# Constant ones rows of the two key stacks: from ScalarE copies to broadcast DMAs on the sync queue

A Trainium2 kernel in raw Bass, reviewed for correctness before it was run.

## The reference

~~~python
import numpy as np
import jax
import jax.numpy as jnp
def _softmax(x, axis=-1):
    return jax.nn.softmax(x, axis=axis)
def _gelu(x):
    return jax.nn.gelu(x, approximate=True)
def _silu(x):
    return jax.nn.silu(x)
def _sigmoid(x):
    return jax.nn.sigmoid(x)
def _layernorm(x, axis=-1, eps=1e-05):
    m = jnp.mean(x, axis=axis, keepdims=True)
    v = jnp.var(x, axis=axis, keepdims=True)
    return (x - m) / jnp.sqrt(v + eps)
def _scatter_add(tgt, idx, src, axis=0):
    return tgt.at[idx].add(src)
def _segment_sum(src, seg, n):
    return jax.ops.segment_sum(src, seg, n)
kernel_name = 'mk_macaron_d1_jaxref_r4_edfe48'
def setup_inputs(seed: int=0):
    np.random.seed(seed)
    _w = jnp.asarray
    def _L0_attn_setup():
        import jax, jax.numpy as jnp
        import numpy as np
        B, T, D = (2, 512, 256)
        H = 16
        HD = D // H
        WINDOW = 128
        N_GLOBAL = 1
        SCALE = 1.0 / np.sqrt(HD)
        def _attend_mask(T):
            idx = jnp.arange(T)
            dist = jnp.abs(idx[:, None] - idx[None, :])
            attend = dist <= WINDOW
            glb = idx < N_GLOBAL
            attend = attend | glb[:, None] | glb[None, :]
            return attend
        key = jax.random.key(seed)
        ks = jax.random.split(key, 5)
        scale_w = 1.0 / np.sqrt(D)
        return {'x': jax.random.normal(ks[0], (B, T, D), dtype=jnp.float32), 'Wq': jax.random.normal(ks[1], (D, D), dtype=jnp.float32) * scale_w, 'Wk': jax.random.normal(ks[2], (D, D), dtype=jnp.float32) * scale_w, 'Wv': jax.random.normal(ks[3], (D, D), dtype=jnp.float32) * scale_w, 'Wo': jax.random.normal(ks[4], (D, D), dtype=jnp.float32) * scale_w}
    _L0_attn_in = _L0_attn_setup()
    def _L0_ffn_setup():
        import jax, jax.numpy as jnp
        import numpy as np
        CAPACITY_FACTOR = 1.25
        key = jax.random.key(seed)
        ks = jax.random.split(key, 6)
        B, S, H, E = (4, 1024, 256, 8)
        scale = 1.0 / np.sqrt(H)
        return {'tokens': jax.random.normal(ks[0], (B, S, H), dtype=jnp.float32), 'gate_w': jax.random.normal(ks[1], (E, H), dtype=jnp.float32) * scale, 'w1': jax.random.normal(ks[2], (E, H, H), dtype=jnp.float32) * scale, 'b1': jax.random.normal(ks[3], (E, H), dtype=jnp.float32) * 0.01, 'w2': jax.random.normal(ks[4], (E, H, H), dtype=jnp.float32) * scale, 'b2': jax.random.normal(ks[5], (E, H), dtype=jnp.float32) * 0.01}
    _L0_ffn_in = _L0_ffn_setup()
    _d = {'L0_attn_x': _L0_attn_in['x'], 'L0_attn_Wq': _L0_attn_in['Wq'], 'L0_attn_Wk': _L0_attn_in['Wk'], 'L0_attn_Wv': _L0_attn_in['Wv'], 'L0_attn_Wo': _L0_attn_in['Wo'], 'L0_ffn_gate_w': _L0_ffn_in['gate_w'], 'L0_ffn_w1': _L0_ffn_in['w1'], 'L0_ffn_b1': _L0_ffn_in['b1'], 'L0_ffn_w2': _L0_ffn_in['w2'], 'L0_ffn_b2': _L0_ffn_in['b2']}
    _x0 = _d['L0_attn_x']
    _d['L0_attn_x'] = jax.random.normal(jax.random.fold_in(jax.random.key(seed), 1), (4, 2048, 256), dtype=_x0.dtype)
    del _x0
    return _d
def reference(L0_attn_x, L0_attn_Wq, L0_attn_Wk, L0_attn_Wv, L0_attn_Wo, L0_ffn_gate_w, L0_ffn_w1, L0_ffn_b1, L0_ffn_w2, L0_ffn_b2):
    def _L0_attn_ref(x, Wq, Wk, Wv, Wo):
        import jax, jax.numpy as jnp
        import numpy as np
        B, T, D = (2, 512, 256)
        H = 16
        HD = D // H
        WINDOW = 128
        N_GLOBAL = 1
        SCALE = 1.0 / np.sqrt(HD)
        def _attend_mask(T):
            idx = jnp.arange(T)
            dist = jnp.abs(idx[:, None] - idx[None, :])
            attend = dist <= WINDOW
            glb = idx < N_GLOBAL
            attend = attend | glb[:, None] | glb[None, :]
            return attend
        Bb, Tt, Dd = x.shape
        q = (x @ Wq.T).reshape(Bb, Tt, H, HD).transpose(0, 2, 1, 3)
        k = (x @ Wk.T).reshape(Bb, Tt, H, HD).transpose(0, 2, 1, 3)
        v = (x @ Wv.T).reshape(Bb, Tt, H, HD).transpose(0, 2, 1, 3)
        attend = _attend_mask(Tt)
        logits = jnp.einsum('bhqd,bhkd->bhqk', q, k) * SCALE
        logits = jnp.where(attend[None, None, :, :], logits, -jnp.inf)
        weights = jax.nn.softmax(logits, axis=-1)
        weights = jnp.nan_to_num(weights)
        out = jnp.einsum('bhqk,bhkd->bhqd', weights, v)
        out = out.transpose(0, 2, 1, 3).reshape(Bb, Tt, Dd)
        return out @ Wo.T
    def _L0_ffn_ref(tokens, gate_w, w1, b1, w2, b2):
        import jax, jax.numpy as jnp
        import numpy as np
        CAPACITY_FACTOR = 1.25
        B, S, H = tokens.shape
        E = gate_w.shape[0]
        N = B * S
        cap = int(CAPACITY_FACTOR * N / E)
        x = tokens.reshape(N, H)
        probs = jax.nn.softmax(x @ gate_w.T, axis=-1)
        top2_w, top2_idx = jax.lax.top_k(probs, 2)
        a_e = top2_idx.reshape(-1)
        a_w = top2_w.reshape(-1)
        tok_id = jnp.arange(2 * N) // 2
        counts = jnp.bincount(a_e, length=E)
        keep = counts <= cap
        valid = keep[a_e]
        onehot = jax.nn.one_hot(a_e, E, dtype=jnp.int32)
        pos = jnp.take_along_axis(jnp.cumsum(onehot, axis=0) - 1, a_e[:, None], axis=1)[:, 0]
        p = jnp.where(valid, jnp.minimum(pos, cap - 1), cap)
        x_a = x[tok_id]
        buf = jnp.zeros((E, cap + 1, H), dtype=x.dtype).at[a_e, p].set(x_a)
        h = jax.nn.silu(jnp.einsum('ech,efh->ecf', buf, w1) + b1[:, None, :])
        y = jnp.einsum('ecf,egf->ecg', h, w2) + b2[:, None, :]
        contrib = y[a_e, p] * (a_w * valid.astype(x.dtype))[:, None]
        out = contrib.reshape(N, 2, H).sum(axis=1)
        return out.reshape(B, S, H)
    x = L0_attn_x
    x = x + 0.5 * _L0_ffn_ref(_layernorm(x, axis=-1), L0_ffn_gate_w, L0_ffn_w1, L0_ffn_b1, L0_ffn_w2, L0_ffn_b2)
    x = x + _L0_attn_ref(_layernorm(x, axis=-1), L0_attn_Wq, L0_attn_Wk, L0_attn_Wv, L0_attn_Wo)
    x = x + 0.5 * _L0_ffn_ref(_layernorm(x, axis=-1), L0_ffn_gate_w, L0_ffn_w1, L0_ffn_b1, L0_ffn_w2, L0_ffn_b2)
    return x
_drawn_inputs = setup_inputs
def setup_inputs(seed=0):
    import zlib
    import numpy as np
    out = dict(_drawn_inputs(seed))
    spreads = {}
    factors = {}
    for name, (base, spread) in spreads.items():
        noise = np.random.default_rng([zlib.crc32(name.encode()), seed]).standard_normal(out[name].shape)
        drawn = base * np.exp(spread * noise) if base else spread * noise
        out[name] = jnp.asarray(drawn.astype(out[name].dtype))
    for name, factor in factors.items():
        out[name] = (out[name] * factor).astype(out[name].dtype)
    return out
~~~

## The kernel before

This version passed the check below.

Parts that the change does not touch are left out, as marked.

~~~python
import concourse.bass as bass
from concourse import mybir
from contextlib import ExitStack
FP32 = mybir.dt.float32
BF16 = mybir.dt.bfloat16
I32 = mybir.dt.int32
ALU = mybir.AluOpType
ACT = mybir.ActivationFunctionType
AX = mybir.AxisListType
B, T, D = 4, 2048, 256
H, HD = 16, 16
E = 8
N = B * T
CAPACITY = int(1.25 * N / E)
EPS = 1e-5
LOGIT_SCALE = 0.25
WINDOW = 128
P = 128
NT = T // P
KC = D // P
HG = 4
NG = H // HG
SP = 32
VW = HD + 1
WIN = 2 * WINDOW + SP
TERMS = 6
KROWS = HD * TERMS
SROWS = KROWS + 3
MASKED = -1.0e30
C_IDENT = 0
C_BAND = C_IDENT + P
C_PICK = C_BAND + 3 * WIN
C_DIAG = C_PICK + NG * SP
C_RANK = C_DIAG + H * VW
C_LOWEST = C_RANK + E
C_END = C_LOWEST + 1
def build(nc, x, wqk, wback, wv, wo, gate, w1, b1, w2, b2, consts, x1, out):
    ctx = ExitStack()
    with ctx:
        def sb(name, shape, dt=FP32):
            return ctx.enter_context(nc.sbuf_tensor(name, shape, dt))
        q_stack = [sb(f"q_stack{i}", [P, HG, T], BF16) for i in range(2)]
        k_stack = [sb(f"k_stack{i}", [P, HG, T + 2 * WINDOW], BF16) for i in range(2)]
        xnT = sb("xnT", [P, KC, T])
        v_sb = sb("v_sb", [P, NT, (H + 1) * VW])
# ... lines 46 to 50 left out
        gate_sum = sb("gate_sum", [P, E])
        std_first = sb("std_first", [P, 2, NT])
        neg_mean = sb("neg_mean", [P, 2, NT])
        mean_move = sb("mean_move", [P, 4])
        late_move = sb("late_move", [P, 4, E])
        attnT = sb("attnT", [P, 2, KC, 2 * P])
        pieces = [sb(f"pieces{i}", [P, 3, 512], BF16) for i in range(2)]
        rest = sb("rest", [P, 512])
        wqk_sb = sb("wqk_sb", [P, NG, KC, P])
        wback_sb = sb("wback_sb", [P, NG, D])
        wv_sb = sb("wv_sb", [P, KC, D + HD])
        wo_sb = sb("wo_sb", [P, KC, D + E])
        gate_sb = sb("gate_sb", [P, KC, E])
        con = sb("con", [P, C_END])
        ones = sb("ones", [P, P])
        neg_half = sb("neg_half", [P, 4])
        v0_all = sb("v0_all", [P, H * VW])
        o_raw = sb("o_raw", [P, 4 * P])
        glob_term = sb("glob_term", [P, 4, HG, VW])
        recip = sb("recip", [P, 4, HG])
        s0T = sb("s0T", [P, NT, H])
        row_max = sb("row_max", [P, 2, HG, NT])
        p0_arg = sb("p0_arg", [P, NT, HG])
        p0 = sb("p0", [P, 2, NT, HG])
        neg_max = [sb(f"neg_max{i}", [NT * HG, P], BF16) for i in range(3)]
        all_logits = sb("all_logits", [P, 2 * B * NT, E])
        logits = [all_logits[:, i * B * NT:(i + 1) * B * NT, :] for i in range(2)]
        stats = sb("stats", [P, 4, 6])
        mean_var = sb("mean_var", [P, 2, 4, 2])
        var_eps = sb("var_eps", [P, 4])
        rstd = sb("rstd", [P, 2, 4])
# ... lines 82 to 97 left out
        masked_o0 = arena[:, 0:H * VW]
        o0_row = arena[0:1, 512:512 + H * VW]
        strip_rows = attnT[:, 0, :, :].rearrange("p k n -> p (k n)")
        wts = rest[:, :].rearrange("p (t e) -> p t e", e=E)
        ident = con[:, C_IDENT:C_IDENT + P]
        take = ident.rearrange("p (h c) -> p h c", c=SP)[:, :, 0:VW]
        band = [con[:, C_BAND + i * WIN:C_BAND + (i + 1) * WIN] for i in range(3)]
        pick = con[:, C_PICK:C_PICK + NG * SP].rearrange("p (g c) -> p g c", g=NG)
        diag = con[:, C_DIAG:C_DIAG + H * VW]
        rank = con[:, C_RANK:C_RANK + E]
        v_heads = v_sb[:, :, :].rearrange("p t (h c) -> p t h c", c=VW)
        v_gates = v_sb[:, :, H * VW:H * VW + E]
        banks = [ctx.enter_context(nc.psum_tensor(f"bank{i}", [P, 512], FP32)) for i in range(8)]
        a_ring, b_ring, o_bank, misc = banks[0:3], banks[3:5], banks[5], banks[6:8]
        names = ["setup_in", "ident_in", "wqk_in", "pick_in", "ones_ready", "wo_in", "half_ready", "x_first0", "x_first1", "x_first2", "x_first3", "x_ring0", "x_ring1", "x_ring2",
                 "wqk_ready", "pads_ready", "k_ones", "v_pads", "wback_in",
                 "stats_ready", "moments_ready", "eps_added", "rstd_ready", "shift_ready", "xn_ready",
                 "base_ready", "logits_in", "move_ready", "moved", "fold_ready",
                 "misc_full0", "misc_full1", "misc_free0", "misc_free1",
                 "peak_ready", "peak0_ready", "sg_ready", "pg_ready", "pg_pads",
                 "row_copied", "row_recip", "row_ready", "first_row", "s0_ready",
                 "piece1_ready", "piece2_ready", "piece3_ready", "stack0", "stack1", "stack2", "stack3",
                 "a_full", "a_free", "key0_ready", "max_piece", "max_rest", "max_stacked", "p0_diff",
                 "p0_arg_ready", "p0_ready", "b_full", "exp_ready", "band_ready", "pv_done", "o_copied",
                 "glob_ready", "o_added", "recip_ready", "stored", "stored0", "stored1", "stored2",
                 "route_step", "route_exp", "counted", "compared", "found",
                 "pe_step", "dve_step", "act_step", "pool_step"]
        sems = {n: ctx.enter_context(nc.semaphore(n)) for n in names}
        nums = [s.num for s in sems.values()]
        assert max(nums) - min(nums) + 1 == len(nums)
        S = sems
        def reset():
            nc.all_engine_barrier(sems_to_clear=range(min(nums), max(nums) + 1))
        def route(logits, flags):
            L = B * NT
# ... lines 133 to 136 left out
            def wide(r):
                return r.unsqueeze(2).to_broadcast([P, L, E])
            rank_all = rank.unsqueeze(1).to_broadcast([P, L, E])
            with nc.Block() as block:
                @block.vector
                def _(dve):
# ... lines 143 to 171 left out
                    step(dve.scalar_tensor_tensor(out=wts[:, :, :], in0=tmp[3], scalar=0.5,
                                                  in1=keep[:, 0:E].unsqueeze(1).to_broadcast([P, L, E]),
                                                  op0=ALU.mult, op1=ALU.mult))
                @block.scalar
# ... lines 176 to 293 left out
        LAG_B, LAG_PV = NT + 4, NT + 7
        LAG_TURN = LAG_PV + 4
        STACK_DMAS = 2 * TERMS
        MAX_STACKED = 16 * 3
        WARM = 36
        BUSY_XT = ((0, 4), (0, 5), (0, 8), (0, 3))
        BUSY_QK = (3, 4, 0, 0)
        BUSY_A = ((0, 0, 0, 1),)
        Q_TERMS = (0, 0, 1, 1, 0, 2)
        K_TERMS = (0, 1, 1, 0, 2, 0)
# ... lines 304 to 311 left out
        QK_AT = (-43, -28, -10, 5, 25, 43, 52, 68, 83, 102, 117, 133, 149, 165, 178, 198)
        QK_APART = (2, 2, 2, 2, 2, 2, 1, 3, 1, 1, 1, 1, 1, 1, 2, 2)
        STACK_LAG = 22
        VALUES_AT = (36, 47, 56, 61, 70, 80, 88, 93)
        VALUES_APART = (2, 1, 1, 2, 2, 1, 1, 0)
        VALUES_AT_OPENING = (36, 47, 56, 61, 71, 80, 88, 94)
        VALUES_APART_OPENING = (1, 1, 1, 2, 2, 1, 1, 0)
        LOGITS_LAG = -2
        FIRST_AT = (-18, -3, 15, 33, 54, 63, 96, 111, 130)
        FIRST_AT_OPENING = (17, 22, 32, 44, 54, 55, 102, 112, 133)
        FIRST_APART = (1, 2, 1, 0, 0, 0, 0, 1, 0)
        EARLY_AT = (-79, -64, -49, -31)
        EARLY = {'LOAD': -20, 'MOMENTS': (1, 3, 5, 7), 'RSTD': 7, 'NORM': (12, 14, 16, 18), 'XT': 19}
        EARLY_AT_OPENING = (-62, -52, -44, -35)
        XT_AT_OPENING = (-40, -31, -24, 6)
        QK_AT_OPENING = (-38, -30, 1, 14, 25, 39, 52, 68, 84, 101, 123, 133, 153, 161, 178, 198)
        OPENING = {'ORDER_HEADS': -55, 'WBACK': -52, 'FOLD': 174, 'K_ONES': 45,
                   'FILL': 20, 'QK_APART': 1, 'STACK': 4, 'STACKS': 12}
        LATE_AT = (99, 115, 131, 146)
        LATE_AT_END = (51, 66, 83, 100)
        LATE = {'LOAD': -6, 'TURN_ATTN': 1, 'PROJECT': ((7, 8, 10, 10), (12, 12, 14, 14)),
                'BASE': 0, 'MOMENTS': (12, 17, 19, 21), 'RSTD': 23, 'STORE': 19}
        OUT_AT = (0, 0, 3, 3, 0, -1, -1, 0, 2, -1, 1, 0, 0, 0, 3, 4)
        OUT = {'TURN': 0, 'ADD': 0, 'RECIP': 1, 'MULT': 1}
        MAX_AT = {'KEY0': -1, 'TURN_MAX': 1, 'MAX': 2, 'PIECES': 3, 'P0': -1, 'EXP0': 6}
        def stages(nb, first):
# ... lines 338 to 340 left out
            def begin(quarter, *event):
                begins.setdefault(quarter, []).append(event)
            def end(quarter, *event):
                ends.setdefault(quarter, []).append(event)
            BATCH, GROUP = 4 * NT * NG, 4 * NT
# ... lines 346 to 380 left out
            for n in range(NG * nb):
                b, g = divmod(n, NG)
                for c in range(4):
                    at, apart = BATCH * b + QK_AT[4 * g + c], QK_APART[4 * g + c]
                    if b == 0:
                        at = QK_AT_OPENING[4 * g + c]
                        apart = apart if n else OPENING["QK_APART"]
                    for part in range(4):
                        begin(at + apart * part, "QK", n, c, part)
                    done = at + 3 * apart + 1
                    opening(done, "PIECE1", n, c)
                    end(done, "REST", n, c)
                    opening(done + 2, "PIECE2", n, c)
                    end(done + 2, "PIECE3", n, c)
                    end(GROUP * n + 16 * c - 44 + STACK_LAG + 1 if b else
                        done + OPENING["STACKS" if n else "STACK"], "STACK", n, c)
                at = GROUP * (n + 1)
                end(at + MAX_AT["KEY0"], "KEY0", n)
                begin(at + MAX_AT["TURN_MAX"], "TURN_MAX", n)
                opening(at + MAX_AT["MAX"], "MAX", n)
# ... lines 401 to 403 left out
                for q in range(4):
                    at = 4 * LAG_TURN + GROUP * n + 16 * q + OUT_AT[4 * g + q]
                    begin(at + OUT["TURN"], "TURN", 4 * n + q)
                    end(at + OUT["ADD"], "OUT_ADD", 4 * n + q)
                    end(at + OUT["RECIP"], "OUT_RECIP", 4 * n + q)
                    end(at + OUT["MULT"], "OUT_MULT", 4 * n + q)
            for b in range(nb):
                for u in range(NT // 2):
                    at, apart = (BATCH * b + VALUES_AT[u], VALUES_APART[u]) if b else \
                        (VALUES_AT_OPENING[u], VALUES_APART_OPENING[u])
                    for part in range(4):
                        t, k = divmod(part, KC)
                        quarter = at + (apart * part if apart else t)
                        begin(quarter, "VALUES", b, 2 * u + t, k)
                        if k == KC - 1:
                            opening(quarter + 1, "VALUES_IN", b, 2 * u + t)
                    if u % 2:
                        end(quarter + LOGITS_LAG, "LOGITS", b, u // 2)
                end(BATCH * b - 40 if b else OPENING["WBACK"], "WBACK", b)
                for stage, at in enumerate(FIRST_AT if b else FIRST_AT_OPENING):
                    at += BATCH * b
                    for part in range(FIRST_PARTS[stage]):
                        begin(at + int(FIRST_APART[stage] * part), "FIRST", b, stage, part)
                    at += int(FIRST_APART[stage] * (FIRST_PARTS[stage] - 1)) + 1
                    opening(at, "FIRST_OUT" if stage == 2 else "FIRST_IN", b, stage)
                    if stage == 2:
                        end(at, "FIRST_IN", b, stage)
            end(OPENING["FILL"], "FILL")
            if first:
                end(OPENING["ORDER_HEADS"], "ORDER_HEADS")
                for i in range(2 * HG):
                    end(OPENING["K_ONES"] + 8 * i, "K_ONES", *divmod(i, HG))
                for half in range(2):
                    begin(OPENING["FOLD"] + 16 * half, "FOLD", half)
                    opening(OPENING["FOLD"] + 16 * half + 1, "FOLD_IN", half)
                at = BATCH * nb + 7
                for op in range(ROUTE_OPS):
                    end(at + 4 * op, "ROUTE", op)
                end(max(at + 4 * ROUTE_OPS, BATCH * nb + 4 * LAG_B) + 4, "COUNT")
            return order, opens, begins, ends
        ROUTE_OPS = 19
        ROUTED = B * NT + (B - 1) * NT
        FIRST_PARTS = (4, 4, 4, 1, 1, 1, 1, 4, 1)
        FILLS = ("XT", "TURN_ATTN", "PROJECT", "QK", "TURN_MAX", "TURN", "VALUES", "FIRST", "FOLD")
        PARTED = ("PROJECT", "QK", "VALUES", "FIRST")
        EMPTIED = {"XT_IN": "XT", "TURN_ATTN_IN": "TURN_ATTN", "PROJECT_IN": "PROJECT", "REST": "QK", "PIECES": "TURN_MAX",
                   "OUT_MULT": "TURN", "VALUES_IN": "VALUES", "FIRST_IN": "FIRST", "FOLD_IN": "FOLD"}
        def schedule(nb, first):
# ... lines 452 to 455 left out
            for k in steps:
# ... lines 457 to 469 left out
                if 0 <= b < items:
                    events.append(("CUT", b))
                q, turn = divmod(k + 3 - LAG_TURN, 4)
                if turn == 0 and 0 <= q < items // 4:
                    events.append(("GLOB", q))
# ... lines 475 to 491 left out
        def attend(nb, dram, batch_at, tiles_at, first):
# ... lines 493 to 554 left out
            with nc.Block() as block:
                @block.sync
                def _(sp):
# ... lines 558 to 574 left out
                    for kind, *n in events:
# ... lines 576 to 589 left out
                        elif kind == "WBACK":
# ... lines 591 to 593 left out
                            for half in range(2):
                                sp.dma_start(wback_sb[64 * half:64 * (half + 1), :, :].rearrange("p g d -> p (g d)"),
                                             wback[64 * half:64 * (half + 1), :, :]
                                             .rearrange("(h d) g n -> d h (g n)", h=HG)).then_inc(S["wback_in"], 16)
                        elif kind == "STACK":
                            g, c = n
# ... lines 600 to 602 left out
                            cols = slice(512 * c, 512 * (c + 1))
                            k_cols = slice(WINDOW + 512 * c, WINDOW + 512 * (c + 1))
                            for piece, ready in enumerate(("piece1_ready", "piece2_ready", "piece3_ready")):
                                sp.wait_ge(S[ready], i + 1)
                                for t in range(TERMS):
                                    at = slice(HD * t, HD * (t + 1))
                                    if Q_TERMS[t] == piece:
                                        sp.dma_start(q_stack[g % 2][at, :, cols], pieces[i % 2][0:64, piece, :])\
                                          .then_inc(stack_sem(i), 16)
                                    if K_TERMS[t] == piece and not (first and g == 0 and t):
                                        sp.dma_start(k_stack[g % 2][at, :, k_cols], pieces[i % 2][64:128, piece, :])\
                                          .then_inc(stack_sem(i), 16)
                        elif kind == "MAX":
                            g, = n
                            sp.wait_ge(*emptied("TURN_MAX", g))
                            for i in range(3):
                                sp.dma_start(q_stack[g % 2][KROWS + i:KROWS + i + 1, :, :], neg_max[i][:, :])\
                                  .then_inc(S["max_stacked"], 16)
                        elif kind == "STORE":
                            i, = n
                            for t in range(4):
                                sp.wait_ge(*emptied("PROJECT", i, t))
                            sp.dma_start(rows(out, i), x_tiles(i)).then_inc(store_of[i][0], 16)
                    for m in range(3):
                        laps = [lap for s, lap in store_of.values() if s is S[f"stored{m}"]]
                        if laps:
                            sp.wait_ge(S[f"stored{m}"], max(laps))
                @block.tensor
                def _(pe):
                    def keep_busy(count):
                        for _ in range(count):
                            pe.matmul(o_bank[:, 0:P], ones[:, :], ones[:, :], start=True, stop=True)
                    if first:
                        pe.wait_ge(S["ones_ready"], 1)
                        keep_busy(WARM)
                        pe.wait_ge(S["ident_in"], 16)
                    for kind, *n in events:
# ... lines 640 to 650 left out
                        elif kind == "FOLD":
# ... lines 652 to 659 left out
                            else:
# ... lines 661 to 667 left out
                                for f in range(KC):
                                    last = pe.matmul(bank_of("FOLD", 1)[:, E * KC:E * (KC + 1)], ones[:, :],
                                                     gate_sb[:, f, :], start=(f == 0), stop=(f == KC - 1))
                            last.then_inc(full_sem("FOLD", half), 1)
# ... lines 672 to 699 left out
                        elif kind == "QK":
                            g, c, part = n
                            half, k = divmod(part, KC)
                            if part == 0:
                                if g == 0 and first:
                                    keep_busy(BUSY_QK[c])
                                if g == 0 and c == 0 and first:
                                    pe.wait_ge(S["wqk_ready"], 1)
                                pe.wait_ge(*emptied("XT", early_index[g // NG, c], 1))
                                claim(pe, "QK", g, c)
# ... lines 710 to 731 left out
                        elif kind == "FIRST":
# ... lines 733 to 744 left out
                            elif stage == 1:
                                if part == 0:
                                    pe.wait_ge(*emptied("FIRST", b, 0))
                                    pe.wait_ge(S["wback_in"], 32 * (b + 1))
                                    claim(pe, "FIRST", b, stage)
                                k, half = divmod(part, 2)
# ... lines 751 to 782 left out
                            elif stage == 6:
                                pe.wait_ge(*emptied("VALUES", b, 0))
                                pe.wait_ge(S["v_pads"], 1)
                                claim(pe, "FIRST", b, stage)
                                last = pe.matmul(m[:, 0:H * VW], ones[0:1, :], v_sb[0:1, 0, 0:H * VW],
                                                 start=True, stop=True)
                            elif stage == 7:
# ... lines 790 to 798 left out
                            elif stage == 8:
                                pe.wait_ge(*emptied("FIRST", b, 7))
                                claim(pe, "FIRST", b, stage)
                                last = pe.matmul(m[0:1, 0:H * VW], ones[:, 0:1], masked_o0,
                                                 start=True, stop=True)
                            if part == FIRST_PARTS[stage] - 1:
                                last.then_inc(full_sem("FIRST", b, stage), 1)
                        elif kind == "A":
                            n, h = n
                            g, t = divmod(n, NT)
                            if first and n < len(BUSY_A):
                                keep_busy(BUSY_A[n][h])
                            if first and n == 0 and h == 0:
                                pe.wait_ge(S["pads_ready"], 1)
                            if h == 0 and t in (0, 3, 7, 11):
                                i = 4 * g + (t + 1) // 4
# ... lines 815 to 818 left out
                            for s in range(4):
                                q = P * t + SP * s
                                last = pe.matmul(a_ring[i % len(a_ring)][SP * s:SP * (s + 1), 0:WIN],
                                                 q_stack[g % 2][0:KROWS, h, q:q + SP],
                                                 k_stack[g % 2][0:KROWS, h, q:q + WIN],
                                                 start=True, stop=True)
                            last.then_inc(S["a_full"], 1)
                        elif kind == "TURN_MAX":
                            g, = n
                            pe.wait_ge(S["key0_ready"], g + 1)
                            claim(pe, "TURN_MAX", g)
                            for s in range(NT * HG // SP):
                                last = pe.matmul(
                                    bank_of("TURN_MAX", g)[SP * s:SP * (s + 1), 0:P],
                                    row_max[:, g % 2, 2 * s:2 * s + 2, :].rearrange("p h t -> p (h t)"), ident,
                                    start=True, stop=True)
                            last.then_inc(full_sem("TURN_MAX", g), 1)
                        elif kind == "B":
                            n, h = n
                            g, j = divmod(n, NT)
                            c0, c1 = window(j)
                            if j == 0 and h == 0:
                                pe.wait_ge(S["max_stacked"], MAX_STACKED * (g + 1))
                                if first and g < 2:
                                    pe.wait_ge(S["k_ones"], HG * (g + 1))
                            i = HG * n + h
                            if i >= len(b_ring):
                                pe.wait_ge(S["exp_ready"], i - len(b_ring) + 1)
                            for s in range(4):
                                start, final = max(c0, SP * s), min(c1, SP * s + WIN)
                                last = pe.matmul(
                                    b_ring[i % len(b_ring)][SP * s:SP * (s + 1), start:final],
                                    k_stack[g % 2][0:SROWS, h, WINDOW + P * j + SP * s:WINDOW + P * j + SP * (s + 1)],
                                    q_stack[g % 2][0:SROWS, h, P * (j - 1) + start:P * (j - 1) + final],
                                    start=True, stop=True)
                            last.then_inc(S["b_full"], 1)
                        elif kind == "PV":
                            n, part = n
                            g, i = divmod(n, NT)
                            j = i - 1 + part
                            if g % NG == 0 and part == 2 or n % (NG * NT) == 0 and part == 1:
# ... lines 860 to 872 left out
                        elif kind == "COUNT":
                            pe.wait_ge(S["exp_ready"], HG * NT * NG * nb)
                            pe.wait_ge(S["route_step"], ROUTE_OPS)
                            for gate in range(2):
                                last = pe.matmul(b_ring[0][0:1, E * gate:E * (gate + 1)], ones[:, 0:1],
                                                 counts[:, gate, :], start=True, stop=True)
                            last.then_inc(S["counted"], 1)
# ... lines 880 to 891 left out
                def _(act):
                    if first:
                        act.wait_ge(S["half_ready"], 1)
                        act.activation(warm[:, :], neg_half[:, 0:1], ACT.Identity)
                        act.wait_ge(S["pads_ready"], 1)
                    for kind, *n in events:
                        if kind == "NORM" and not on_vector(n[0]):
# ... lines 899 to 919 left out
                        elif kind == "XT_IN":
                            i, p = n
                            act.wait_ge(*filled("XT", i, p))
                            act.activation(turned(i)[:, :, 2 * P * p:2 * P * (p + 1)],
                                           bank_of("XT", i, p)[:, :].rearrange("p (k n) -> p k n", k=KC),
                                           ACT.Copy).then_inc(free_sem("XT", i, p), 1)
                        elif kind == "TURN_ATTN_IN" and not drained(kind, n[0]):
                            i, p = n
# ... lines 928 to 931 left out
                            act.activation(attnT[:, p, :, :],
                                           bank_of("TURN_ATTN", i, p)[:, :].rearrange("p (k n) -> p k n", k=KC),
                                           ACT.Copy).then_inc(free_sem("TURN_ATTN", i, p), 1)
                        elif kind == "PIECE1":
                            g, c = n
# ... lines 937 to 939 left out
                            act.wait_ge(*filled("QK", g, c))
                            act.activation(pieces[i % 2][:, 0, :], bank_of("QK", g, c)[:, :], ACT.Copy)\
                               .then_inc(S["piece1_ready"], 1)
                        elif kind == "STACK" and n[0] == 0 and first:
                            _, c = n
                            k_cols = slice(WINDOW + 512 * c, WINDOW + 512 * (c + 1))
                            for piece, ready in enumerate(("piece1_ready", "piece2_ready", "piece3_ready")):
                                act.wait_ge(S[ready], c + 1)
                                for t in range(1, TERMS):
                                    if K_TERMS[t] == piece:
                                        act.dma_start(k_stack[0][HD * t:HD * (t + 1), :, k_cols],
                                                      pieces[c % 2][64:128, piece, :]).then_inc(stack_sem(c), 16)
                        elif kind == "PIECE2":
                            g, c = n
                            i = 4 * g + c
                            act.wait_ge(*emptied("QK", g, c))
                            act.activation(pieces[i % 2][:, 1, :], rest[:, :], ACT.Copy)\
                               .then_inc(S["piece2_ready"], 1)
                        elif kind == "VALUES_IN":
# ... lines 959 to 962 left out
                            act.activation(v_heads[:, t, :, 0:HD],
                                           bank_of("VALUES", b, t)[:, 0:D + HD].rearrange("p (h c) -> p h c", c=HD),
                                           ACT.Copy).then_inc(free_sem("VALUES", b, t), 1)
                        elif kind == "FIRST_OUT":
                            b, stage = n
                            act.wait_ge(*filled("FIRST", b, 2))
                            act.activation(strip_rows, bank_of("FIRST", b, 2)[:, :], ACT.Copy)\
                               .then_inc(free_sem("FIRST", b, 2), 1)
                        elif kind == "FIRST_IN" and n[1] == 5:
# ... lines 972 to 977 left out
                            act.wait_ge(S["p0_arg_ready"], g + 1)
                            if g >= 2:
                                act.wait_ge(S["glob_ready"], 4 * (g - 1))
                            act.activation(p0[:, g % 2, :, :], p0_arg[:, :, :], ACT.Exp,
                                           scale=LOGIT_SCALE).then_inc(S["p0_ready"], 1)
                        elif kind == "B":
                            n, h = n
                            g, j = divmod(n, NT)
                            c0, c1 = window(j)
                            if n >= 4 and h == 0:
                                act.wait_ge(S["pv_done"], pv_count(n - 3, 0))
                            i = HG * n + h
                            act.wait_ge(S["b_full"], i + 1)
                            act.activation(probs[:, j % 4, h, c0:c1], b_ring[i % len(b_ring)][:, c0:c1],
                                           ACT.Exp, scale=LOGIT_SCALE).then_inc(S["exp_ready"], 1)
                        elif kind == "K_ONES":
                            stack, h = n
                            act.activation(k_stack[stack][KROWS:SROWS, h, :].rearrange("p (a b) -> p a b", b=P),
                                           ones[KROWS:SROWS, :].unsqueeze(1)
                                           .to_broadcast([SROWS - KROWS, (T + 2 * WINDOW) // P, P]),
                                           ACT.Copy).then_inc(S["k_ones"], 1)
                        elif kind == "ROUTE" and n[0] == 1:
                            _, wide, _ = route_view()
                            act.wait_ge(S["route_step"], 2)
                            act.activation(wide[1], wide[0], ACT.Exp).then_inc(S["route_exp"], 1)
                        elif kind == "COPY_OUT" and not drained(kind, n[0]):
                            n, = n
                            act.wait_ge(S["pv_done"], pv_count(4 * n + 3, 2))
                            if n:
                                act.wait_ge(*filled("TURN", n - 1))
                            act.activation(o_raw[:, :], o_bank[:, :], ACT.Copy).then_inc(S["o_copied"], 1)
                @block.gpsimd
                def _(pool):
                    for kind, *n in events:
                        if kind == "RSTD":
                            i, = n
# ... lines 1014 to 1036 left out
                            else:
# ... lines 1038 to 1041 left out
                                pool.tensor_tensor(late_move[:, :, :],
                                                   mean_move[:, :].unsqueeze(2).to_broadcast([P, 4, E]),
                                                   gate_sum[:, :].unsqueeze(1).to_broadcast([P, 4, E]), ALU.mult)\
                                    .then_inc(S["moved"], 1)
                                pool.wait_ge(S["moved"], 2 * late + 1)
# ... lines 1047 to 1050 left out
                                pool.tensor_tensor(logits[1][:, tiles_at(b, c), :], late_move[:, :, :],
                                                   rstd[:, i % 2, :].unsqueeze(2).to_broadcast([P, 4, E]), ALU.mult)\
                                    .then_inc(S["shift_ready"], 1)
                        elif kind == "FILL":
                            pool.memset(v_heads[:, :, 0:H, HD], 1.0).then_inc(S["v_pads"], 1)
                        elif kind == "LOGITS":
                            b, c = n
# ... lines 1058 to 1096 left out
                        elif kind == "CUT":
                            n, = n
                            g, j = divmod(n, NT)
                            pool.wait_ge(S["exp_ready"], HG * (n + 1))
                            if j > 0:
# ... lines 1102 to 1110 left out
                        elif kind == "GLOB":
                            n, = n
                            g, quartet = divmod(n, 4)
                            pool.wait_ge(S["p0_ready"], g + 1)
                            if g % NG == 0 and quartet == 0:
# ... lines 1116 to 1118 left out
                            at = VW * HG * (g % NG)
                            pool.tensor_tensor(
                                glob_term[:, :, :, :],
                                v0_all[:, at:at + VW * HG]
                                .rearrange("p (o h c) -> p o h c", o=1, c=VW).to_broadcast([P, 4, HG, VW]),
                                p0[:, g % 2, 4 * quartet:4 * quartet + 4, :].unsqueeze(3)
                                .to_broadcast([P, 4, HG, VW]), ALU.mult).then_inc(S["glob_ready"], 1)
                @block.vector
                def _(dve):
                    if first:
                        dve.memset(ones[:, :], 1.0).then_inc(S["ones_ready"], 1)
                        dve.memset(neg_half[:, :], -0.5).then_inc(S["half_ready"], 1)
                        for m in b_ring:
                            dve.memset(m[:, :], 0.0)
                        dve.memset(wv_sb[:, :, D + E:], 0.0)
                        for s in range(2):
                            dve.memset(k_stack[s][0:KROWS, :, 0:WINDOW], 0.0)
                            last = dve.memset(k_stack[s][0:KROWS, :, WINDOW + T:], 0.0)
                        last.then_inc(S["pads_ready"], 1)
                    for kind, *n in events:
                        if kind == "MOMENTS":
                            i, t = n
                            phase, b, c, _ = order[i]
                            if t == 0 and phase == "EARLY":
                                dve.wait_ge(*x_loaded(i))
                            if t == 0 and i >= 2:
                                dve.wait_ge(S["shift_ready"], i - 1)
                            if phase == "LATE":
                                dve.wait_ge(*emptied("PROJECT", i, t))
                            if 4 * i + t >= 4:
                                dve.wait_ge(S["moments_ready"], 4 * i + t - 3)
# ... lines 1150 to 1161 left out
                        elif kind == "ROUTE":
                            op, = n
                            values, wide, rows = route_view()
                            spread = [r.unsqueeze(2).to_broadcast([P, ROUTED, E]) for r in rows]
                            ranks = rank.unsqueeze(1).to_broadcast([P, ROUTED, E])
                            if op:
                                dve.wait_ge(S["route_step"], op)
# ... lines 1169 to 1210 left out
                        elif kind == "ORDER_HEADS":
                            dve.wait_ge(S["wqk_in"], 16)
                            dve.tensor_copy(
                                wqk_sb[:, :, :, :].rearrange("p g k (x d h) -> p (g k x) d h", x=2, h=HG),
                                wqk_raw.rearrange("p (x h d) -> p x d h", h=HG, d=HD)).then_inc(S["wqk_ready"], 1)
                        elif kind == "PROJECT_IN":
                            i, t = n
# ... lines 1218 to 1418 left out
def kernel(**inputs):
# ... lines 1420 to 1439 left out
    for name, array in laid.items():
        arrays[f"in_{name}"] = np.ascontiguousarray(array)
        args[name] = nc.dram_tensor(f"in_{name}", array.shape, FP32, kind="ExternalInput").ap()
    x1 = nc.dram_tensor("x1_scratch", (B, T, D), FP32, kind="Internal").ap()
    out = nc.dram_tensor("out_x", (B, T, D), FP32, kind="ExternalOutput").ap()
# ... lines 1445 to 1448 left out
~~~

## The change

Rows 96 to 98 of each `k_stack` hold ones, so that the `B` matmul adds the three bf16 pieces of the negated row maximum. The old code wrote these rows with eight ScalarE copies in the busy opening. The new code fills a small bf16 tile `key_ones` once on VectorE, and the sync engine broadcasts it into each stack with one DMA, two in all. ScalarE is thereby relieved of eight large activations, and TensorE waits on `k_ones` in units of 16.

~~~diff
--- before.py
+++ after.py
@@ -62,8 +62,9 @@
         wo_sb = sb("wo_sb", [P, KC, D + E])
         gate_sb = sb("gate_sb", [P, KC, E])
         con = sb("con", [P, C_END])
         ones = sb("ones", [P, P])
+        key_ones = sb("key_ones", [P, 512], BF16)
         neg_half = sb("neg_half", [P, 4])
         v0_all = sb("v0_all", [P, H * VW])
         o_raw = sb("o_raw", [P, 4 * P])
         glob_term = sb("glob_term", [P, 4, HG, VW])
@@ -109,9 +110,9 @@
         v_gates = v_sb[:, :, H * VW:H * VW + E]
         banks = [ctx.enter_context(nc.psum_tensor(f"bank{i}", [P, 512], FP32)) for i in range(8)]
         a_ring, b_ring, o_bank, misc = banks[0:3], banks[3:5], banks[5], banks[6:8]
         names = ["setup_in", "ident_in", "wqk_in", "pick_in", "ones_ready", "wo_in", "half_ready", "x_first0", "x_first1", "x_first2", "x_first3", "x_ring0", "x_ring1", "x_ring2",
-                 "wqk_ready", "pads_ready", "k_ones", "v_pads", "wback_in",
+                 "wqk_ready", "pads_ready", "k_ones", "key_ones_ready", "v_pads", "wback_in",
                  "stats_ready", "moments_ready", "eps_added", "rstd_ready", "shift_ready", "xn_ready",
                  "base_ready", "logits_in", "move_ready", "moved", "fold_ready",
                  "misc_full0", "misc_full1", "misc_free0", "misc_free1",
                  "peak_ready", "peak0_ready", "sg_ready", "pg_ready", "pg_pads",
@@ -430,10 +431,10 @@
                         end(at, "FIRST_IN", b, stage)
             end(OPENING["FILL"], "FILL")
             if first:
                 end(OPENING["ORDER_HEADS"], "ORDER_HEADS")
-                for i in range(2 * HG):
-                    end(OPENING["K_ONES"] + 8 * i, "K_ONES", *divmod(i, HG))
+                for i in range(2):
+                    end(OPENING["K_ONES"] + 32 * i, "K_ONES", i)
                 for half in range(2):
                     begin(OPENING["FOLD"] + 16 * half, "FOLD", half)
                     opening(OPENING["FOLD"] + 16 * half + 1, "FOLD_IN", half)
                 at = BATCH * nb + 7
@@ -617,8 +618,15 @@
                             sp.wait_ge(*emptied("TURN_MAX", g))
                             for i in range(3):
                                 sp.dma_start(q_stack[g % 2][KROWS + i:KROWS + i + 1, :, :], neg_max[i][:, :])\
                                   .then_inc(S["max_stacked"], 16)
+                        elif kind == "K_ONES":
+                            stack, = n
+                            sp.wait_ge(S["key_ones_ready"], 1)
+                            rows_of = k_stack[stack][KROWS:SROWS, :, :].rearrange("p h n -> p (h n)").rearrange("p (a b) -> p a b", b=512)
+                            sp.dma_start(rows_of, key_ones[KROWS:SROWS, :].unsqueeze(1)
+                                         .to_broadcast([SROWS - KROWS, HG * (T + 2 * WINDOW) // 512, 512]))\
+                              .then_inc(S["k_ones"], 16)
                         elif kind == "STORE":
                             i, = n
                             for t in range(4):
                                 sp.wait_ge(*emptied("PROJECT", i, t))
@@ -839,9 +847,9 @@
                             c0, c1 = window(j)
                             if j == 0 and h == 0:
                                 pe.wait_ge(S["max_stacked"], MAX_STACKED * (g + 1))
                                 if first and g < 2:
-                                    pe.wait_ge(S["k_ones"], HG * (g + 1))
+                                    pe.wait_ge(S["k_ones"], 16 * (g + 1))
                             i = HG * n + h
                             if i >= len(b_ring):
                                 pe.wait_ge(S["exp_ready"], i - len(b_ring) + 1)
                             for s in range(4):
@@ -989,14 +997,8 @@
                             i = HG * n + h
                             act.wait_ge(S["b_full"], i + 1)
                             act.activation(probs[:, j % 4, h, c0:c1], b_ring[i % len(b_ring)][:, c0:c1],
                                            ACT.Exp, scale=LOGIT_SCALE).then_inc(S["exp_ready"], 1)
-                        elif kind == "K_ONES":
-                            stack, h = n
-                            act.activation(k_stack[stack][KROWS:SROWS, h, :].rearrange("p (a b) -> p a b", b=P),
-                                           ones[KROWS:SROWS, :].unsqueeze(1)
-                                           .to_broadcast([SROWS - KROWS, (T + 2 * WINDOW) // P, P]),
-                                           ACT.Copy).then_inc(S["k_ones"], 1)
                         elif kind == "ROUTE" and n[0] == 1:
                             _, wide, _ = route_view()
                             act.wait_ge(S["route_step"], 2)
                             act.activation(wide[1], wide[0], ACT.Exp).then_inc(S["route_exp"], 1)
@@ -1130,8 +1132,9 @@
                         dve.memset(neg_half[:, :], -0.5).then_inc(S["half_ready"], 1)
                         for m in b_ring:
                             dve.memset(m[:, :], 0.0)
                         dve.memset(wv_sb[:, :, D + E:], 0.0)
+                        dve.memset(key_ones[:, :], 1.0).then_inc(S["key_ones_ready"], 1)
                         for s in range(2):
                             dve.memset(k_stack[s][0:KROWS, :, 0:WINDOW], 0.0)
                             last = dve.memset(k_stack[s][0:KROWS, :, WINDOW + T:], 0.0)
                         last.then_inc(S["pads_ready"], 1)
~~~

## The check

The check is the build for the chip, then a run in the instruction-level simulator with its race detector on. The run must end, and the outputs must be finite and agree with the reference within bounds. The ways it can end:

A. it passes
B. a data race: two accesses to the same memory (SBUF, PSUM or DRAM) that nothing orders, a PSUM bank conflict among them
C. a semaphore race: a wait that different increments can meet, or an increment or clear that is not ordered with a wait and can change what the wait sees
D. deadlock or hang: instructions wait on each other for ever, whether the build finds the cycle, the simulator stops, or the run times out
E. NaN or inf turns up in an output or on the way
F. wrong values: finite, but they differ from the reference by more than the check allows
G. a read of memory that was never written or still holds another tile's data, or an access out of bounds
H. the build refuses the kernel: no space, an operand or instruction that the hardware rules do not allow, or a check of the builder such as low-precision accumulation
I. the chip stops the program with an error

## The review, before the run

**`k_ones`: two DMAs on one semaphore, with an intermediate wait.** This is the riskiest place.

- Both transfers end in `.then_inc(S["k_ones"], 16)`. TensorE waits `pe.wait_ge(S["k_ones"], 16 * (g + 1))`, which is 16 before group 0's first `B` and 32 before group 1's.
- The transfers are placed at quarters 45 and 45 + 32 = 77.
- The first `B` is at step `LAG_B = NT + 4 = 20`, which is quarter 80. The second transfer therefore comes before TensorE's first wait in the event list.

What could hold the second transfer back until that wait has passed?

- The `K_ONES` branch on the sync engine waits only for `key_ones_ready >= 1`, which is met once and for all.
- Between the two transfers the sync engine also runs `STACK` and `MAX`. Their visible waits are on `piece*_ready` and on `emptied("TURN_MAX", g)`. Neither implies that the first ones transfer landed, nor that TensorE passed its wait.
- Nothing but TensorE's own wait observes `k_ones`. Nothing seen thus keeps the second transfer back until TensorE's wait for 16 has passed.

The Trainium skill's DMA page says completion is not FIFO per issuing engine. It also says a DMA's 16 is made of separate increments, so a value below the joint total does not tell which transfer landed.

By that page's rule, a destination and source of three partitions use k = 3 engines. The sequencer then posts 13 at once for each transfer. Two issued transfers give 26, so `k_ones` can reach 16 before any ones row of stack 0 has arrived.

The old code had no such problem. Its eight increments of 1 came from ScalarE in program order, so `HG * (g + 1)` named exactly the first four copies.

The rest of the kernel avoids this pattern:

- It uses `x_first0..3`, `x_ring0..2`, `stored0..2` and `stack0..3` for transfers that may overlap.
- `max_stacked` is shared across groups, but group g+1's transfers follow a `TURN_MAX` that TensorE issues after its wait for group g.
- The second `k_ones` transfer has no such link.

Timing makes wrong data unlikely, since the first transfer is issued about 35 quarters early. A race detector judges by order, not by timing.

**Data in `k_stack` rows 96:99.** Only `K_ONES` writes them in the code shown. `A` reads `0:KROWS`, `B` reads `0:SROWS`, and the pad memsets and `STACK` stay below row 96. For stack 1 the wait for 32 covers both transfers. For stack 0 the wait for 16 does not by itself show that its transfer landed.

**`key_ones`.** VectorE's memset increments `key_ones_ready` to 1 and the sync engine waits for 1. All 512 columns are written, so there is no unwritten read.

**Shapes and dtype.** HG·(T + 2·WINDOW) = 4·2304 = 9216 = 18·512. Source and destination are both `[3, 18, 512]` bf16, so there is no cast. The step-0 dimension is on the source, where repeats are allowed. Each destination element is named once, and partitions come from dim 0.

**Event shape.** `end(..., "K_ONES", i)` matches `stack, = n`. The ScalarE branch is gone, so no consumer still unpacks two values.

**Deadlock.** The VectorE memset waits on nothing, and both transfers precede group 0's `B`. The totals 16 and 32 are reached, so there is no cycle.

**Removed ScalarE work.** ScalarE reads `ones` nowhere else in the code shown. No other wait visibly depended on the copies for order.

**Reset and second pass.** TensorE's wait for 32 lies inside the first pass, so no increment is left for the clear. The ones rows persist, and the wait is guarded by `first and g < 2`.

**Space.** `key_ones` takes 1 KiB per partition. The declarations shown, with an estimate for the hidden ones, leave room, though this cannot be fully summed. One more semaphore stays below the 256 on the core, of which some are reserved.

**Numerics.** 1.0 is exact in bf16, so the values equal the old ones.

**Least trusted place:** `pe.wait_ge(S["k_ones"], 16 * (g + 1))` at g = 0. A semaphore per stack, or a wait for 32 in both groups, would close it.

Chances: A 17%, B 7%, C 69%, D 1%, E 1%, F 1%, G 1%, H 3%, I 0%.

Forecast: C.

## The result

The version failed with a semaphore race.

~~~text
SemaphoreRace: SP (I-160) increments semaphore 116:k_ones from 16 to 32 and is not ordered after PE (I-2165)'s wait for it >= 16, which can be met by SP (I-124) (incremented it to 16) and also by this update: on hardware the wait may pass after either.
~~~

## The repair

A later version passed the same check. Against the failing version:

~~~diff
--- before.py
+++ after.py
@@ -105,19 +105,19 @@
         band = [con[:, C_BAND + i * WIN:C_BAND + (i + 1) * WIN] for i in range(3)]
         pick = con[:, C_PICK:C_PICK + NG * SP].rearrange("p (g c) -> p g c", g=NG)
         diag = con[:, C_DIAG:C_DIAG + H * VW]
         rank = con[:, C_RANK:C_RANK + E]
         v_heads = v_sb[:, :, :].rearrange("p t (h c) -> p t h c", c=VW)
         v_gates = v_sb[:, :, H * VW:H * VW + E]
         banks = [ctx.enter_context(nc.psum_tensor(f"bank{i}", [P, 512], FP32)) for i in range(8)]
         a_ring, b_ring, o_bank, misc = banks[0:3], banks[3:5], banks[5], banks[6:8]
         names = ["setup_in", "ident_in", "wqk_in", "pick_in", "ones_ready", "wo_in", "half_ready", "x_first0", "x_first1", "x_first2", "x_first3", "x_ring0", "x_ring1", "x_ring2",
-                 "wqk_ready", "pads_ready", "k_ones", "key_ones_ready", "v_pads", "wback_in",
+                 "wqk_ready", "pads_ready", "k_ones0", "k_ones1", "key_ones_ready", "v_pads", "wback_in",
                  "stats_ready", "moments_ready", "eps_added", "rstd_ready", "shift_ready", "xn_ready",
                  "base_ready", "logits_in", "move_ready", "moved", "fold_ready",
                  "misc_full0", "misc_full1", "misc_free0", "misc_free1",
                  "peak_ready", "peak0_ready", "sg_ready", "pg_ready", "pg_pads",
                  "row_copied", "row_recip", "row_ready", "first_row", "s0_ready",
                  "piece1_ready", "piece2_ready", "piece3_ready", "stack0", "stack1", "stack2", "stack3",
                  "a_full", "a_free", "key0_ready", "max_piece", "max_rest", "max_stacked", "p0_diff",
                  "p0_arg_ready", "p0_ready", "b_full", "exp_ready", "band_ready", "pv_done", "o_copied",
                  "glob_ready", "o_added", "recip_ready", "stored", "stored0", "stored1", "stored2",
@@ -619,19 +619,19 @@
                             for i in range(3):
                                 sp.dma_start(q_stack[g % 2][KROWS + i:KROWS + i + 1, :, :], neg_max[i][:, :])\
                                   .then_inc(S["max_stacked"], 16)
                         elif kind == "K_ONES":
                             stack, = n
                             sp.wait_ge(S["key_ones_ready"], 1)
                             rows_of = k_stack[stack][KROWS:SROWS, :, :].rearrange("p h n -> p (h n)").rearrange("p (a b) -> p a b", b=512)
                             sp.dma_start(rows_of, key_ones[KROWS:SROWS, :].unsqueeze(1)
                                          .to_broadcast([SROWS - KROWS, HG * (T + 2 * WINDOW) // 512, 512]))\
-                              .then_inc(S["k_ones"], 16)
+                              .then_inc(S[f"k_ones{stack}"], 16)
                         elif kind == "STORE":
                             i, = n
                             for t in range(4):
                                 sp.wait_ge(*emptied("PROJECT", i, t))
                             sp.dma_start(rows(out, i), x_tiles(i)).then_inc(store_of[i][0], 16)
                     for m in range(3):
                         laps = [lap for s, lap in store_of.values() if s is S[f"stored{m}"]]
                         if laps:
                             sp.wait_ge(S[f"stored{m}"], max(laps))
@@ -842,19 +842,19 @@
                                     start=True, stop=True)
                             last.then_inc(full_sem("TURN_MAX", g), 1)
                         elif kind == "B":
                             n, h = n
                             g, j = divmod(n, NT)
                             c0, c1 = window(j)
                             if j == 0 and h == 0:
                                 pe.wait_ge(S["max_stacked"], MAX_STACKED * (g + 1))
                                 if first and g < 2:
-                                    pe.wait_ge(S["k_ones"], 16 * (g + 1))
+                                    pe.wait_ge(S[f"k_ones{g}"], 16)
                             i = HG * n + h
                             if i >= len(b_ring):
                                 pe.wait_ge(S["exp_ready"], i - len(b_ring) + 1)
                             for s in range(4):
                                 start, final = max(c0, SP * s), min(c1, SP * s + WIN)
                                 last = pe.matmul(
                                     b_ring[i % len(b_ring)][SP * s:SP * (s + 1), start:final],
                                     k_stack[g % 2][0:SROWS, h, WINDOW + P * j + SP * s:WINDOW + P * j + SP * (s + 1)],
                                     q_stack[g % 2][0:SROWS, h, P * (j - 1) + start:P * (j - 1) + final],
~~~

## Why

**The fault.** One semaphore counts two DMA transfers that may be in flight together, and one of its waits asks for only part of the total.

The sync engine runs the `K_ONES` branch twice, because the schedule has `for i in range(2):` under `if first:`. Each trip ends in `.then_inc(S["k_ones"], 16)`. No other line shown increments `k_ones`, so the first transfer takes it from 0 to 16 and the second from 16 to 32. These are SP I-124 (stack 0) and SP I-160 (stack 1) in the message.

TensorE waits `pe.wait_ge(S["k_ones"], 16 * (g + 1))` under `first and g < 2`. The wait for 16 can only be the one at g = 0, so it is PE I-2165.

**Why the wait and the second increment are unordered.**

- The second transfer would have to be issued after TensorE passed its wait for 16, or after a wait for the first transfer. In its own branch the sync engine waits only on `key_ones_ready`, which VectorE raises once, early.
- Between the two transfers the sync engine also runs group 0's `MAX`. Its wait `emptied("TURN_MAX", g)` does depend on TensorE.
- `TURN_MAX` for group 0 stands at quarter 64 + 1 = 65. The first `B` stands at about 4 · `LAG_B` = 80, if steps are four quarters long. That dependency lies before TensorE's wait and proves nothing after it.

To the detector, either transfer's increment can therefore meet TensorE's wait for 16. The tool says just this: the wait "can be met by SP (I-124) (incremented it to 16) and also by this update".

The wait for 32 at g = 1 has no such defect. It needs every increment there is.

The removed ScalarE code could use an intermediate wait. It raised `k_ones` by 1 per copy from one engine, so four increments meant the first four copies.

**The repair.** All three hunks belong to it:

- `"k_ones0", "k_ones1"` in `names` makes two semaphores.
- `.then_inc(S[f"k_ones{stack}"], 16)` gives each transfer its own.
- `pe.wait_ge(S[f"k_ones{g}"], 16)` waits for the full count of the transfer that fills the stack group g reads. For g = 0 and 1, `g % 2` equals the stack index.

Each semaphore now has one producer that reaches exactly 16 and one wait for 16, so no other increment can satisfy it. This cures the fault: the ones rows of stack 0 are tied to their own transfer. The version passed the check.

Waiting for 32 in both groups on the old single semaphore should also remove the ambiguity, at the price of tying group 0 to stack 1's transfer (not run).

**Not settled.** No run shows whether any wrong value was ever computed; the check stopped at the semaphore. The exact place of the `B` events rests on schedule lines left out above.

## On a chip

No harm is shown: the Trainium skill's DMA page says that when two DMAs in flight share a semaphore, a later one's early engine completions can fill the count, and it reports stale reads on trn2 from that. By its rule for three partitions, each transfer would post 13 at once, so two give 26, a count that does not by itself show that stack 0's ones rows have landed. The first transfer comes far earlier in the schedule; no chip run is shown.

## The review in hindsight

The review was right. The deciding step was to ask what could hold the second transfer back until TensorE had passed its wait. It listed the sync engine's waits and concluded that "the second `k_ones` transfer has no such link". It also compared this with `max_stacked`, which shares a semaphore across groups but has a `TURN_MAX` in between. With group 1's `TURN_MAX` at quarter 129 and group 0's `B` at about 80, that comparison holds.

One point was left loose. The review said of `STACK` and `MAX` that neither implies TensorE passed its wait, but did not place group 0's `TURN_MAX` (65) against the first `B` (about 80). That number closes the path through `TURN_MAX`. The `STACK` waits between the two transfers (group 1, at quarters 58 and 68) also reach back to TensorE, through `piece1_ready` and `QK`, and those `QK` parts stand at quarter 55 or earlier, again before the first `B`.

## What to carry to other kernels

When constant writes move from a compute engine to DMAs, redo every wait on their semaphore: an intermediate count that named the first few in-order increments may no longer name a particular transfer. For each wait below the total, find a line that holds the next transfer back until that wait has passed or until the transfers it counts have completed. If there is none, give each transfer its own semaphore, as this repair did. A dependency through the waiting engine helps only if it comes after the wait in that engine's program, or after a point at which that engine already knew that the transfers it counts have completed.
